# A change to a kernel

A Trainium2 kernel in Tile for eight cores. Each change is traced through the code before it is run; then its result is given, and at the end why.

## The inputs

From the reference program:

~~~python
kernel_name = 'mk_adaln_d1_jaxref_r8_ef8d47'
~~~

The reference program's inputs, by name, type and shape, before any split over the cores:

~~~text
L0_attn_x: bfloat16 [16, 256, 128]
L0_attn_inW_f: bfloat16 [512, 128]
L0_attn_convW_f: bfloat16 [256, 1, 4]
L0_attn_convB_f: bfloat16 [256]
L0_attn_xpW_f: bfloat16 [40, 256]
L0_attn_dtW_f: bfloat16 [256, 8]
L0_attn_dtB_f: bfloat16 [256]
L0_attn_Alog_f: bfloat16 [256, 16]
L0_attn_Dp_f: bfloat16 [256]
L0_attn_outW_f: bfloat16 [128, 256]
L0_attn_inW_b: bfloat16 [512, 128]
L0_attn_convW_b: bfloat16 [256, 1, 4]
L0_attn_convB_b: bfloat16 [256]
L0_attn_xpW_b: bfloat16 [40, 256]
L0_attn_dtW_b: bfloat16 [256, 8]
L0_attn_dtB_b: bfloat16 [256]
L0_attn_Alog_b: bfloat16 [256, 16]
L0_attn_Dp_b: bfloat16 [256]
L0_attn_outW_b: bfloat16 [128, 256]
L0_ffn_router_w: bfloat16 [8, 128]
L0_ffn_w1: bfloat16 [8, 128, 256]
L0_ffn_w2: bfloat16 [8, 256, 128]
L0_c: bfloat16 [16, 128]
L0_wmod: bfloat16 [128, 768]
~~~

## The kernel

This version passes the check below. Lines that stand in the diff are not repeated here, as marked.

~~~python
from concourse import mybir
import concourse.bass as bass
AF = mybir.ActivationFunctionType
ALU = mybir.AluOpType
# ... lines 5 to 11 stand in the diff
def kernel(tc, ins, outs):
    nc = tc.nc
    I = {k[3:]: v for k, v in ins.items()}
    out = outs[0]
    S = ("f", "b")
    W = lambda name, s: I[f"attn_{name}_{s}"]
    with tc.sbuf_pool(name="const", bufs=1) as cp, \
            tc.sbuf_pool(name="work", bufs=1) as wp, \
            tc.tile_pool(name="scratch", bufs=1, space=bass.MemoryType.DRAM) as dp, \
            tc.tile_pool(name="psum", bufs=2, space=bass.MemoryType.PSUM) as pp:
        def big(name):
            return pp.tile([128, 1024], F32, name=name, tag="big")
        def acc(name):
# ... lines 25 to 322 stand in the diff
                n = 0
                for i in range(2):
                    for c in range(2):
                        nc.tensor.matmul(ps[:, 128 * j:128 * j + 128],
# ... lines 327 to 333 stand in the diff
            mv2 = wp.tile([128, 2, 2], F32, name=f"mv2_{b}")
            for j in range(2):
                nc.vector.bn_stats(st2[:, j, :], x1[:, j, :])
                nc.vector.bn_aggr(mv2[:, j, :], st2[:, j, :])
            ve2 = wp.tile([128, 2], F32, name=f"ve2_{b}")
# ... lines 339 to 361 stand in the diff
            for j in range(2):
                nc.vector.max(mx[:, j, :], lg[:, j, :])
                nc.vector.max_index(ix[:, j, :], mx[:, j, :], lg[:, j, :])
            nc.vector.tensor_copy(ixf[:], ix[:, :, 0:2])
            dd = wp.tile([128, 2], F32, name=f"dd_{b}")
# ... lines 367 to 372 stand in the diff
            wf = wp.tile([128, 2, 2, 8], F32, name=f"wf_{b}")
            for j in range(2):
                for k in range(2):
                    nc.vector.tensor_scalar(wf[:, k, j, :], iota8[:], ixf[:, j, k:k + 1], ww[:, k, j:j + 1],
# ... lines 377 to 422 stand in the diff
~~~

## The check

Each version is built for the chip and then run in the instruction-level simulator with its race detector on. The run must end, and the outputs must be finite and agree with the reference within bounds. A version can fail by a data race, a semaphore race, a deadlock, NaN or inf, wrong values, a read of memory that it has not written, or a refusal by the build. The simulator fills memory that was never written with NaN and refuses most reads of bytes that still belong to an earlier tile. Tile gives a tile its slot at its first write; tiles of one tag take their slots in the order in which the code first writes them, while other ready work may be reordered; a deadlock over slots is found when the kernel is built.

## Change 1, to the kernel above

~~~diff
--- before.py
+++ after.py
@@ -5,7 +5,7 @@
 BF = mybir.dt.bfloat16
 F32 = mybir.dt.float32
 U32 = mybir.dt.uint32
-LAG = 4
+LAG = 5
 def input_shard_spec():
     ax = ("core_a", "core_b", "hbm")
     return {"L0_attn_x": (ax, None, None), "L0_c": (ax, None)}
@@ -25,298 +25,367 @@
             return pp.tile([128, 512], F32, name=name, tag="acc")
         def misc(name):
             return pp.tile([128, 512], F32, name=name, tag="misc")
+        def k1(shape, dt, name):
+            return wp.tile(shape, dt, name=name, tag="k1", bufs=14)
+        rowsA = cp.tile([6, 128], BF, name="rowsA")
+        rowsB = cp.tile([8, 128], BF, name="rowsB")
         x_sb = cp.tile([128, 4, 128], BF, name="x_sb")
-        for b in range(2):
-            nc.sync.dma_start(out=x_sb[:, 2 * b:2 * b + 2, :],
-                              in_=I["attn_x"][b, :, :].rearrange("(p j) d -> p j d", j=2))
-        rows = cp.tile([14, 128], BF, name="rows")
-        nc.scalar.dma_start(out=rows[12:14, :], in_=I["c"][:, :])
+        cw = cp.tile([128, 4, 4], BF, name="cw")
         wmod = cp.tile([128, 768], BF, name="wmod")
-        nc.scalar.dma_start(out=wmod[:], in_=I["wmod"][:, :])
-        cw = cp.tile([128, 4, 4], BF, name="cw")
-        inw = {}
-        for i, s in enumerate(S):
-            nc.scalar.dma_start(out=cw[:, 2 * i:2 * i + 2, :],
-                                in_=W("convW", s)[:, :, :].rearrange("(c p) o k -> p c (o k)", p=128))
-            inw[s] = cp.tile([128, 4, 128], BF, name=f"inw_{s}")
+        al = cp.tile([128, 4, 16], BF, name="al")
+        inw, xpn, dtn, own = {}, {}, {}, {}
+        for s in S:
+            inw[s] = k1([128, 4, 128], BF, f"inw_{s}")
+            xpn[s] = cp.tile([40, 256], BF, name=f"xpn_{s}")
+            dtn[s] = cp.tile([128, 2, 8], BF, name=f"dtn_{s}")
+            own[s] = cp.tile([128, 256], BF, name=f"own_{s}")
+        def ld_cw(eng, i):
+            eng.dma_start(out=cw[:, 2 * i:2 * i + 2, :],
+                          in_=W("convW", S[i])[:, :, :].rearrange("(c p) o k -> p c (o k)", p=128))
+        def ld_row(eng, t, r, ap):
+            eng.dma_start(out=t[r:r + 2, :], in_=ap.rearrange("(c p) -> c p", c=2))
+        def ld_inw(s):
             nc.sync.dma_start(out=inw[s][:], in_=W("inW", s)[:, :].rearrange("(c p) d -> p c d", p=128))
-        for i, s in enumerate(S):
-            for j, nm in enumerate(("convB", "dtB", "Dp")):
-                r = i * 6 + j * 2
-                nc.sync.dma_start(out=rows[r:r + 2, :], in_=W(nm, s)[:].rearrange("(c p) -> c p", c=2))
-        xpn, dtn, alog, own = {}, {}, {}, {}
-        al = cp.tile([128, 4, 16], BF, name="al")
-        for i, s in enumerate(S):
-            xpn[s] = cp.tile([40, 256], BF, name=f"xpn_{s}")
+        def ld_small(i):
+            s = S[i]
             nc.sync.dma_start(out=xpn[s][:], in_=W("xpW", s)[:, :])
-            dtn[s] = cp.tile([128, 2, 8], BF, name=f"dtn_{s}")
             nc.sync.dma_start(out=dtn[s][:], in_=W("dtW", s)[:, :].rearrange("(c p) r -> p c r", p=128))
-            nc.sync.dma_start(out=al[:, 2 * i:2 * i + 2, :],
-                              in_=W("Alog", s)[:, :].rearrange("(c p) n -> p c n", p=128))
+            nc.sync.dma_start(out=al[:, 2 * i:2 * i + 2, :], in_=W("Alog", s)[:, :].rearrange("(c p) n -> p c n", p=128))
+        nc.sync.dma_start(out=x_sb[:].rearrange("p (b j) d -> p b (j d)", b=2),
+                          in_=I["attn_x"][:, :, :].rearrange("b (p j) d -> p b (j d)", j=2))
+        ld_cw(nc.scalar, 0)
+        ld_inw("f")
+        nc.gpsimd.dma_start(out=rowsA[4:6, :], in_=I["c"][:, :])
+        nc.sync.dma_start(out=wmod[:], in_=I["wmod"][:, :])
+        ld_row(nc.gpsimd, rowsA, 0, W("convB", "f")[:])
+        ld_row(nc.gpsimd, rowsA, 2, W("dtB", "f")[:])
+        ld_small(0)
+        ld_cw(nc.sync, 1)
+        ld_inw("b")
+        ld_small(1)
+        for r, (nm, s) in enumerate((("convB", "b"), ("dtB", "b"), ("Dp", "f"), ("Dp", "b"))):
+            ld_row(nc.sync, rowsB, 2 * r, W(nm, s)[:])
         for s in S:
-            own[s] = cp.tile([128, 256], BF, name=f"own_{s}")
             nc.sync.dma_start(out=own[s][:], in_=W("outW", s)[:, :])
         rw = cp.tile([8, 128], BF, name="rw")
         nc.sync.dma_start(out=rw[:], in_=I["ffn_router_w"][:, :])
         w1 = cp.tile([128, 8, 256], BF, name="w1")
-        nc.sync.dma_start(out=w1[:], in_=I["ffn_w1"][:, :, :].rearrange("e d f -> d e f"))
-        w2 = cp.tile([128, 8, 2, 128], BF, name="w2")
-        for e in range(8):
-            nc.sync.dma_start(out=w2[:, e, :, :], in_=I["ffn_w2"][e, :, :].rearrange("(c p) d -> p c d", p=128))
+        w2 = cp.tile([128, 16, 128], BF, name="w2")
         ones = cp.tile([128, 128], F32, name="ones")
         nc.vector.memset(ones[:], 1.0)
-        ident = cp.tile([128, 128], BF, name="ident")
-        identf = cp.tile([128, 128], F32, name="identf")
-        nc.gpsimd.affine_select(ident[:], ones[:], pattern=[[1, 128]], compare_op=ALU.is_equal,
-                                fill=0.0, base=0, channel_multiplier=-1)
-        nc.gpsimd.affine_select(identf[:], ones[:], pattern=[[1, 128]], compare_op=ALU.is_equal,
-                                fill=0.0, base=0, channel_multiplier=-1)
-        iota8 = cp.tile([128, 8], F32, name="iota8")
-        nc.gpsimd.iota(iota8[:], pattern=[[1, 8]], base=0, channel_multiplier=0,
-                       allow_small_or_imprecise_dtypes=True)
-        nhalf = cp.tile([128, 4], F32, name="nhalf")
-        nc.vector.memset(nhalf[:], -0.5)
+        warm = wp.tile([128, 512], BF, name="warm", tag="h_", bufs=3)
+        nc.vector.memset(warm[:], 0.0)
         hpad = cp.tile([128, 2, 262], BF, name="hpad")
         nc.vector.memset(hpad[:, :, 0:3], 0.0)
         nc.vector.memset(hpad[:, :, 259:262], 0.0)
-        diagc = cp.tile([128, 4, 4, 128], BF, name="diagc", tag="p4", bufs=4)
-        for i in range(2):
-            nc.gpsimd.affine_select(diagc[:, 2 * i:2 * i + 2, :, :].rearrange("p a k e -> p (a k) e"),
+        nhalf = cp.tile([128, 4], F32, name="nhalf")
+        nc.vector.memset(nhalf[:], -0.5)
+        ident = cp.tile([128, 128], BF, name="ident")
+        identf = cp.tile([128, 128], F32, name="identf")
+        for t in (ident, identf):
+            nc.gpsimd.affine_select(t[:], ones[:], pattern=[[1, 128]], compare_op=ALU.is_equal,
+                                    fill=0.0, base=0, channel_multiplier=-1)
+        pw = big("ps_warm")
+        for _ in range(10):
+            nc.tensor.matmul(pw[:, 0:512], lhsT=warm[:, 0:128], rhs=warm[:], start=True, stop=True)
+        diagc = {}
+        def mk_diagc(i):
+            diagc[i] = wp.tile([128, 2, 4, 128], BF, name=f"diagc{i}", tag="k2", bufs=2)
+            nc.gpsimd.affine_select(diagc[i][:].rearrange("p a k e -> p (a k) e"),
                                     cw[:, 2 * i:2 * i + 2, :].rearrange("p a k -> p (a k)").unsqueeze(2).to_broadcast([128, 8, 128]),
                                     pattern=[[0, 8], [1, 128]], compare_op=ALU.is_equal,
                                     fill=0.0, base=0, channel_multiplier=-1)
-        wmodf = cp.tile([128, 768], F32, name="wmodf", tag="p4", bufs=4)
-        nc.vector.tensor_copy(wmodf[:], wmod[:])
+        mk_diagc(0)
+        st = wp.tile([128, 4, 6], F32, name="st")
+        mv = wp.tile([128, 4, 2], F32, name="mv")
+        ve = wp.tile([128, 4], F32, name="ve")
+        rstd = wp.tile([128, 4], F32, name="rstd")
+        for j in range(4):
+            nc.vector.bn_stats(st[:, j, :], x_sb[:, j, :])
+            nc.vector.bn_aggr(mv[:, j, :], st[:, j, :])
+        nc.vector.tensor_scalar_add(ve[:], mv[:, :, 1], 1e-5)
+        nc.gpsimd.tensor_tensor(rstd[:], ve[:], nhalf[:], ALU.pow)
+        A = cp.tile([128, 4, 16], F32, name="A")
+        def mk_A(i):
+            ea = wp.tile([128, 32], F32, name=f"ea{i}")
+            nc.scalar.activation(ea[:], al[:, 2 * i:2 * i + 2, :].rearrange("p a n -> p (a n)"), AF.Exp)
+            nc.vector.tensor_scalar_mul(A[:, 2 * i:2 * i + 2, :].rearrange("p a n -> p (a n)"), ea[:], -1.0)
+        vecA = cp.tile([128, 4], F32, name="vecA")
+        vecB = cp.tile([128, 8], F32, name="vecB")
+        csil = cp.tile([128, 2], F32, name="csil")
         ps = misc("ps_rows")
-        nc.tensor.matmul(ps[:, 0:14], lhsT=rows[:], rhs=ident[0:14, 0:14], start=True, stop=True)
-        vec = cp.tile([128, 12], F32, name="vec")
-        csil = cp.tile([128, 2], F32, name="csil")
-        nc.scalar.activation(csil[:], ps[:, 12:14], AF.Silu)
-        nc.vector.tensor_copy(vec[:], ps[:, 0:12])
-        convB = lambda i, c: vec[:, 6 * i + c:6 * i + c + 1]
-        dtB = lambda i, c: vec[:, 6 * i + 2 + c:6 * i + 3 + c]
-        Dp = lambda i, c: vec[:, 6 * i + 4 + c:6 * i + 5 + c]
+        nc.tensor.matmul(ps[:, 0:6], lhsT=rowsA[:], rhs=ident[0:6, 0:6], start=True, stop=True)
+        nc.scalar.activation(csil[:], ps[:, 4:6], AF.Silu)
+        nc.vector.tensor_copy(vecA[:], ps[:, 0:4])
+        convB = lambda i, c: vecA[:, c:c + 1] if i == 0 else vecB[:, c:c + 1]
+        dtB = lambda i, c: vecA[:, 2 + c:3 + c] if i == 0 else vecB[:, 2 + c:3 + c]
+        Dp = lambda i, c: vecB[:, 4 + 2 * i + c:5 + 2 * i + c]
+        cs3 = cp.tile([128, 3, 2], BF, name="cs3")
+        cr = wp.tile([128, 2, 2], F32, name="cr")
+        nc.vector.tensor_copy(cs3[:, 0, :], csil[:])
+        nc.vector.tensor_sub(cr[:, 0, :], csil[:], cs3[:, 0, :])
+        nc.vector.tensor_copy(cs3[:, 1, :], cr[:, 0, :])
+        nc.vector.tensor_sub(cr[:, 1, :], cr[:, 0, :], cs3[:, 1, :])
+        nc.vector.tensor_copy(cs3[:, 2, :], cr[:, 1, :])
         ps = misc("ps_mod")
         for j in range(6):
-            nc.tensor.matmul(ps[:, 2 * j:2 * j + 2], lhsT=wmodf[:, 128 * j:128 * j + 128], rhs=csil[:],
-                             start=True, stop=True)
+            for k in range(3):
+                nc.tensor.matmul(ps[:, 2 * j:2 * j + 2], lhsT=wmod[:, 128 * j:128 * j + 128], rhs=cs3[:, k, :],
+                                 start=(k == 0), stop=(k == 2))
         mod = cp.tile([128, 12], F32, name="mod")
         nc.vector.tensor_copy(mod[:], ps[:, 0:12])
         sc1 = cp.tile([128, 4], F32, name="sc1")
         nc.vector.tensor_scalar_add(sc1[:, 0:2], mod[:, 2:4], 1.0)
-        nc.vector.tensor_scalar_add(sc1[:, 2:4], mod[:, 8:10], 1.0)
         sa = lambda b: mod[:, b:b + 1]
         sb = lambda b: mod[:, 6 + b:7 + b]
-        gt = cp.tile([128, 3, 4], F32, name="gt")
-        gates = cp.tile([128, 4], F32, name="gates")
-        for i, col in enumerate((4, 10)):
-            g = mod[:, col:col + 2]
-            sl = slice(2 * i, 2 * i + 2)
-            nc.vector.tensor_scalar(gt[:, 0, sl], g, 0.0, 2.0, ALU.is_ge, ALU.mult)
-            nc.vector.tensor_scalar(gt[:, 0, sl], gt[:, 0, sl], -1.0, None, ALU.add)
-            nc.vector.tensor_mul(gt[:, 1, sl], g, gt[:, 0, sl])
-            nc.vector.tensor_scalar(gt[:, 1, sl], gt[:, 1, sl], 0.25, None, ALU.max)
-            nc.vector.tensor_mul(gates[:, sl], gt[:, 1, sl], gt[:, 0, sl])
-        st = wp.tile([128, 4, 6], F32, name="st")
-        mv = wp.tile([128, 4, 2], F32, name="mv")
-        for j in range(4):
-            nc.vector.bn_stats(st[:, j, :], x_sb[:, j, :])
-            nc.vector.bn_aggr(mv[:, j, :], st[:, j, :])
-        ve = wp.tile([128, 4], F32, name="ve")
-        rstd = wp.tile([128, 4], F32, name="rstd")
-        nc.vector.tensor_scalar_add(ve[:], mv[:, :, 1], 1e-5)
-        nc.gpsimd.tensor_tensor(rstd[:], ve[:], nhalf[:], ALU.pow)
-        xh = wp.tile([128, 4, 128], BF, name="xh")
-        for j in range(4):
-            nc.vector.tensor_scalar(xh[:, j, :], x_sb[:, j, :], mv[:, j, 0:1], rstd[:, j:j + 1],
-                                    ALU.subtract, ALU.mult)
-        ps = acc("ps_xT")
-        for j in range(4):
-            nc.tensor.matmul(ps[:, 128 * j:128 * j + 128], lhsT=xh[:, j, :], rhs=ident[:], start=True, stop=True)
-        for b in range(2):
-            nc.vector.tensor_scalar(hpad[:, b, 3:259].rearrange("p (t j) -> p j t", j=2),
-                                    ps[:, 256 * b:256 * b + 256].rearrange("p (j t) -> p j t", j=2),
-                                    sc1[:, b:b + 1], sa(b), ALU.mult, ALU.add)
         cxw, zw, xpT, dtT = {}, {}, {}, {}
-        for i, s in enumerate(S):
-            cxw[s] = cp.tile([128, 2, 4, 128], BF, name=f"cxw_{s}", tag="p4", bufs=4)
-            pb = big("ps_cx")
-            for c in range(2):
-                nc.tensor.matmul(pb[:, 512 * c:512 * c + 512], lhsT=inw[s][:, c, :],
-                                 rhs=diagc[:, 2 * i + c, :, :].rearrange("p k e -> p (k e)"), start=True, stop=True)
-            nc.scalar.copy(cxw[s][:, 0, :, :].rearrange("p k e -> p (k e)"), pb[:, 0:512])
-            nc.vector.tensor_copy(cxw[s][:, 1, :, :].rearrange("p k e -> p (k e)"), pb[:, 512:1024])
+        def prep_conv(i):
+            s = S[i]
+            cxw[s] = cp.tile([128, 2, 4, 128], BF, name=f"cxw_{s}")
+            for c in range(2):
+                ps = acc("ps_cx")
+                nc.tensor.matmul(ps[:], lhsT=inw[s][:, c, :], rhs=diagc[i][:, c, :, :].rearrange("p k e -> p (k e)"),
+                                 start=True, stop=True)
+                (nc.scalar.copy if c == 0 or i == 1 else nc.vector.tensor_copy)(
+                    cxw[s][:, c, :, :].rearrange("p k e -> p (k e)"), ps[:])
+        def prep_small(i):
+            s = S[i]
+            xpT[s] = cp.tile([128, 2, 48], BF, name=f"xpT_{s}")
+            dtT[s] = cp.tile([8, 256], BF, name=f"dtT_{s}")
+            nc.vector.memset(xpT[s][:, :, 24:32], 0.0)
+            ps = misc("ps_xp")
+            for c in range(2):
+                nc.tensor.matmul(ps[:, 40 * c:40 * c + 40], lhsT=xpn[s][:, 128 * c:128 * c + 128],
+                                 rhs=ident[0:40, 0:40], start=True, stop=True)
+            for c in range(2):
+                nc.tensor.matmul(ps[0:8, 128 + 128 * c:256 + 128 * c], lhsT=dtn[s][:, c, :], rhs=ident[:],
+                                 start=True, stop=True)
+            pv = ps[:, 0:80].rearrange("p (c e) -> p c e", c=2)
+            nc.scalar.copy(xpT[s][:, :, 0:24], pv[:, :, 0:24])
+            nc.scalar.copy(xpT[s][:, :, 32:48], pv[:, :, 24:40])
+            nc.scalar.copy(dtT[s][:], ps[0:8, 128:384])
+        def prep_z(s):
             zw[s] = cp.tile([128, 256], BF, name=f"zw_{s}")
             ps = misc("ps_zw")
             for c in range(2):
                 nc.tensor.matmul(ps[:, 128 * c:128 * c + 128], lhsT=inw[s][:, 2 + c, :], rhs=ident[:],
                                  start=True, stop=True)
             nc.scalar.copy(zw[s][:], ps[:, 0:256])
-            xpT[s] = cp.tile([128, 2, 40], BF, name=f"xpT_{s}")
-            dtT[s] = cp.tile([8, 256], BF, name=f"dtT_{s}")
-            ps = misc("ps_xp")
-            for c in range(2):
-                nc.tensor.matmul(ps[:, 40 * c:40 * c + 40], lhsT=xpn[s][:, 128 * c:128 * c + 128],
-                                 rhs=ident[0:40, 0:40], start=True, stop=True)
-            for c in range(2):
-                nc.tensor.matmul(ps[0:8, 128 + 128 * c:256 + 128 * c], lhsT=dtn[s][:, c, :], rhs=ident[:],
-                                 start=True, stop=True)
-            nc.vector.tensor_copy(xpT[s][:].rearrange("p c e -> p (c e)"), ps[:, 0:80])
-            nc.scalar.copy(dtT[s][:], ps[0:8, 128:384])
-        u, sz = {}, {}
-        for i, s in enumerate(S):
+        mk_A(0)
+        prep_conv(0)
+        prep_small(0)
+        def ln1(b):
+            xh = wp.tile([128, 2, 128], BF, name=f"xh{b}")
+            for j in range(2):
+                q = 2 * b + j
+                nc.vector.tensor_scalar(xh[:, j, :], x_sb[:, q, :], mv[:, q, 0:1], rstd[:, q:q + 1],
+                                        ALU.subtract, ALU.mult)
+            ps = misc("ps_xT")
+            for j in range(2):
+                nc.tensor.matmul(ps[:, 128 * j:128 * j + 128], lhsT=xh[:, j, :], rhs=ident[:], start=True, stop=True)
+            nc.vector.tensor_scalar(hpad[:, b, 3:259].rearrange("p (t j) -> p j t", j=2),
+                                    ps[:, 0:256].rearrange("p (j t) -> p j t", j=2),
+                                    sc1[:, b:b + 1], sa(b), ALU.mult, ALU.add)
+        u, sz, delta, duT, dtt, dB, cbc = {}, {}, {}, {}, {}, {}, {}
+        for s in S:
+            for c in range(2):
+                u[s, c] = cp.tile([128, 512], BF, name=f"u_{s}{c}")
+                delta[s, c] = cp.tile([128, 512], F32, name=f"delta_{s}{c}")
+                sz[s, c] = cp.tile([128, 512], BF, name=f"sz_{s}{c}")
+        def st_u(i, b):
+            s = S[i]
             for c in range(2):
                 ps = acc("ps_u")
                 for k in range(4):
                     o = k if s == "f" else 6 - k
-                    nc.tensor.matmul(ps[:], lhsT=cxw[s][:, c, k, :], rhs=hpad[:, :, o:o + 256],
+                    nc.tensor.matmul(ps[:, 0:256], lhsT=cxw[s][:, c, k, :], rhs=hpad[:, b, o:o + 256],
                                      start=(k == 0), stop=(k == 3))
-                u[s, c] = cp.tile([128, 512], BF, name=f"u_{s}{c}")
-                nc.scalar.activation(u[s, c][:], ps[:], AF.Silu, bias=convB(i, c))
-        Bt, dtt, cbc = {}, {}, {}
-        for i, s in enumerate(S):
-            ps = misc("ps_dt")
-            for c in range(2):
-                nc.tensor.matmul(ps[0:8, :], lhsT=xpT[s][:, c, 0:8], rhs=u[s, c][:], start=(c == 0), stop=(c == 1))
-            dtt[s] = cp.tile([8, 512], BF, name=f"dtt_{s}")
-            nc.vector.tensor_copy(dtt[s][:], ps[0:8, :])
+                nc.scalar.activation(u[s, c][:, 256 * b:256 * b + 256], ps[:, 0:256], AF.Silu, bias=convB(i, c))
+        def st_proj(i, b, split):
+            s = S[i]
+            ub = [u[s, c][:, 256 * b:256 * b + 256] for c in range(2)]
+            ps = misc("ps_dc")
+            for c in range(2):
+                nc.tensor.matmul(ps[0:48, 0:256], lhsT=xpT[s][:, c, :], rhs=ub[c], start=(c == 0), stop=(c == 1))
+            dtt[s, b] = cp.tile([8, 256], BF, name=f"dtt_{s}{b}")
+            nc.vector.tensor_copy(dtt[s, b][:], ps[0:8, 0:256])
+            ct = cp.tile([48, 256], BF, name=f"ct_{s}{b}")
+            nc.vector.tensor_copy(ct[32:48, :], ps[32:48, 0:256])
+            cd = dp.tile([16, 256], BF, name=f"cd_{s}{b}")
+            nc.sync.dma_start(out=cd[:], in_=ct[32:48, :])
+            cbc[s, b] = cp.tile([128, 16, 256], BF, name=f"cbc_{s}{b}", tag="cbc", bufs=3)
+            for g in range(split):
+                n = 16 // split
+                nc.sync.dma_start(out=cbc[s, b][:, n * g:n * g + n, :],
+                                  in_=cd[n * g:n * g + n, :].unsqueeze(0).to_broadcast([128, n, 256]))
             ps = misc("ps_B")
-            for tb in range(4):
+            for k in range(2):
                 for c in range(2):
-                    nc.tensor.matmul(ps[:, 16 * tb:16 * tb + 16], lhsT=u[s, c][:, 128 * tb:128 * tb + 128],
+                    nc.tensor.matmul(ps[:, 16 * k:16 * k + 16], lhsT=ub[c][:, 128 * k:128 * k + 128],
                                      rhs=xpT[s][:, c, 8:24], start=(c == 0), stop=(c == 1))
-            Bt[s] = cp.tile([128, 4, 16], BF, name=f"Bt_{s}")
-            nc.vector.tensor_copy(Bt[s][:].rearrange("p a n -> p (a n)"), ps[:, 0:64])
-            ps = acc("ps_C")
-            for c in range(2):
-                nc.tensor.matmul(ps[0:16, :], lhsT=xpT[s][:, c, 24:40], rhs=u[s, c][:], start=(c == 0), stop=(c == 1))
-            ct = cp.tile([16, 512], BF, name=f"ct_{s}")
-            nc.vector.tensor_copy(ct[:], ps[0:16, :])
-            cd = dp.tile([16, 512], BF, name=f"cd_{s}")
-            nc.sync.dma_start(out=cd[:], in_=ct[:])
-            for b in range(2):
-                cbc[s, b] = cp.tile([128, 16, 256], BF, name=f"cbc_{s}{b}", tag="cbc", bufs=3)
-                nc.sync.dma_start(out=cbc[s, b][:],
-                                  in_=cd[:, 256 * b:256 * b + 256].unsqueeze(0).to_broadcast([128, 16, 256]))
-        for i, s in enumerate(S):
-            for c in range(2):
-                ps = acc("ps_z")
+            Bt = cp.tile([128, 2, 16], BF, name=f"Bt_{s}{b}")
+            nc.vector.tensor_copy(Bt[:].rearrange("p a n -> p (a n)"), ps[:, 0:32])
+            for k in range(2):
+                dB[s, 2 * b + k] = cp.tile([128, 16, 128], BF, name=f"dB_{s}{2 * b + k}", tag="dB", bufs=6)
+            for g in range(split):
+                n = 16 // split
+                for k in range(2):
+                    nc.gpsimd.affine_select(dB[s, 2 * b + k][:, n * g:n * g + n, :],
+                                            Bt[:, k, n * g:n * g + n].unsqueeze(2).to_broadcast([128, n, 128]),
+                                            pattern=[[0, n], [1, 128]], compare_op=ALU.is_equal,
+                                            fill=0.0, base=0, channel_multiplier=-1)
+        def st_delta(i, b):
+            s = S[i]
+            for c in range(2):
+                ps = acc("ps_v")
+                nc.tensor.matmul(ps[:, 0:256], lhsT=dtT[s][:, 128 * c:128 * c + 128], rhs=dtt[s, b][:],
+                                 start=True, stop=True)
+                nc.scalar.activation(delta[s, c][:, 256 * b:256 * b + 256], ps[:, 0:256], AF.Softplus, bias=dtB(i, c))
+        def st_du(i, b, eng):
+            s = S[i]
+            duT[s, b] = cp.tile([128, 2, 256], BF, name=f"duT_{s}{b}")
+            du = []
+            for c in range(2):
+                d = wp.tile([128, 256], BF, name=f"du{c}", tag=f"du{c}", bufs=2)
+                eng.tensor_mul(d[:], delta[s, c][:, 256 * b:256 * b + 256], u[s, c][:, 256 * b:256 * b + 256])
+                du.append(d)
+            ps = misc("ps_duT")
+            for c in range(2):
+                for k in range(2):
+                    nc.tensor.matmul(ps[:, 256 * k + 128 * c:256 * k + 128 * c + 128],
+                                     lhsT=du[c][:, 128 * k:128 * k + 128], rhs=ident[:], start=True, stop=True)
+            nc.vector.tensor_copy(duT[s, b][:].rearrange("p a d -> p (a d)"), ps[:])
+        def st_z(s):
+            for c in range(2):
+                ps = misc("ps_z")
                 nc.tensor.matmul(ps[:], lhsT=zw[s][:, 128 * c:128 * c + 128], rhs=hpad[:, :, 3:259],
                                  start=True, stop=True)
-                sz[s, c] = cp.tile([128, 512], BF, name=f"sz_{s}{c}")
                 nc.scalar.activation(sz[s, c][:], ps[:], AF.Silu)
-        delta, duT = {}, {}
-        for i, s in enumerate(S):
-            for c in range(2):
-                ps = acc("ps_v")
-                nc.tensor.matmul(ps[:], lhsT=dtT[s][:, 128 * c:128 * c + 128], rhs=dtt[s][:], start=True, stop=True)
-                delta[s, c] = cp.tile([128, 512], F32, name=f"delta_{s}{c}")
-                nc.scalar.activation(delta[s, c][:], ps[:], AF.Softplus, bias=dtB(i, c))
-        for i, s in enumerate(S):
-            du = [None, None]
-            for c in range(2):
-                du[c] = cp.tile([128, 512], BF, name=f"du_{s}{c}")
-                nc.vector.tensor_mul(du[c][:], delta[s, c][:], u[s, c][:])
-            duT[s] = cp.tile([128, 4, 256], BF, name=f"duT_{s}")
-            for h in range(2):
-                ps = misc("ps_duT")
-                for k in range(2):
-                    tb = 2 * h + k
-                    for c in range(2):
-                        nc.tensor.matmul(ps[:, 256 * k + 128 * c:256 * k + 128 * c + 128],
-                                         lhsT=du[c][:, 128 * tb:128 * tb + 128], rhs=ident[:], start=True, stop=True)
-                nc.vector.tensor_copy(duT[s][:, 2 * h:2 * h + 2, :].rearrange("p a d -> p (a d)"), ps[:])
-        ea = cp.tile([128, 64], F32, name="ea")
-        nc.scalar.activation(ea[:], al[:].rearrange("p a n -> p (a n)"), AF.Exp)
-        A = cp.tile([128, 4, 16], F32, name="A")
-        nc.vector.tensor_scalar_mul(A[:].rearrange("p a n -> p (a n)"), ea[:], -1.0)
-        dB = {}
-        for s in S:
-            for b in range(2):
-                for k in range(2):
-                    tb = 2 * b + k
-                    dB[s, tb] = cp.tile([128, 16, 128], BF, name=f"dB_{s}{tb}", tag="dB", bufs=6)
-                    nc.gpsimd.affine_select(dB[s, tb][:], Bt[s][:, tb, :].unsqueeze(2).to_broadcast([128, 16, 128]),
-                                            pattern=[[0, 16], [1, 128]], compare_op=ALU.is_equal,
-                                            fill=0.0, base=0, channel_multiplier=-1)
-        dgD = cp.tile([128, 4, 128], BF, name="dgD")
-        for i in range(2):
-            for c in range(2):
-                nc.vector.tensor_scalar(dgD[:, 2 * i + c, :], ident[:], Dp(i, c), None, ALU.mult)
-        owT = cp.tile([128, 2, 2, 2, 128], BF, name="owT")
-        hga = cp.tile([128, 2], F32, name="hga")
-        nc.vector.tensor_scalar_mul(hga[:], gates[:, 0:2], 0.5)
         for b in range(2):
-            for i, s in enumerate(S):
-                ows = wp.tile([128, 256], BF, name=f"ows{b}{i}")
-                nc.vector.tensor_scalar(ows[:], own[s][:], hga[:, b:b + 1], None, ALU.mult)
-                ps = misc("ps_ow")
-                for c in range(2):
-                    nc.tensor.matmul(ps[:, 128 * c:128 * c + 128], lhsT=ows[:, 128 * c:128 * c + 128], rhs=ident[:],
-                                     start=True, stop=True)
-                nc.scalar.copy(owT[:, b, i, :, :].rearrange("p c o -> p (c o)"), ps[:, 0:256])
-        gbb = cp.tile([128, 2, 128], F32, name="gbb")
+            ln1(b)
+            st_u(0, b)
+            st_proj(0, b, 4 if b == 0 else 1)
         for b in range(2):
-            dg = wp.tile([128, 128], F32, name=f"dg{b}")
-            nc.vector.tensor_scalar(dg[:], identf[:], gates[:, 2 + b:3 + b], None, ALU.mult)
-            ps = misc("ps_gb")
-            nc.tensor.matmul(ps[:, 0:128], lhsT=ones[:], rhs=dg[:], start=True, stop=True)
-            nc.scalar.copy(gbb[:, b, :], ps[:, 0:128])
-        rT = cp.tile([128, 8], F32, name="rT")
-        ps = misc("ps_rT")
-        nc.tensor.matmul(ps[:, 0:8], lhsT=rw[:], rhs=ident[0:8, 0:8], start=True, stop=True)
-        nc.vector.tensor_copy(rT[:], ps[:, 0:8])
+            st_delta(0, b)
+            st_du(0, b, nc.vector)
         groups = [(i, c, g) for i in range(2) for c in range(2) for g in range(4)]
         dA, yps, yg = {}, {}, {}
-        order = []
-        for q in range(16 + LAG):
-            if q < 16:
-                order.append((q, 0))
-            if q >= LAG:
-                order.append((q - LAG, 1))
+        dgD = cp.tile([128, 4, 128], BF, name="dgD")
         cnt = [0]
+        def exps(q):
+            i, c, g = groups[q]
+            s = S[i]
+            t = wp.tile([128, 2, 4, 256], F32, name="dA", tag="dA", bufs=LAG + 2)
+            dA[q] = t
+            rc = 0 if s == "f" else 255
+            nc.vector.memset(t[:, :, :, rc:rc + 1], 0.0)
+            lo = 1 if s == "f" else 0
+            src = delta[s, c][:].rearrange("p (b t) -> p b t", b=2)
+            for bs in ((slice(0, 1), slice(1, 2)) if q == 0 else (slice(0, 2),)):
+                for k in range(4):
+                    nc.scalar.activation(t[:, bs, k, lo:lo + 255], src[:, bs, lo:lo + 255], AF.Exp,
+                                         scale=A[:, 2 * i + c, 4 * g + k:4 * g + k + 1])
         def scan_group(q, b):
             i, c, g = groups[q]
             s = S[i]
-            if b == 0:
-                t = wp.tile([128, 2, 4, 256], F32, name="dA", tag="dA", bufs=LAG + 2)
-                dA[q] = t
-                rc = 0 if s == "f" else 255
-                nc.vector.memset(t[:, :, :, rc:rc + 1], 0.0)
-                lo = 1 if s == "f" else 0
-                src = delta[s, c][:].rearrange("p (b t) -> p b t", b=2)
-                for k in range(4):
-                    nc.scalar.activation(t[:, :, k, lo:lo + 255], src[:, :, lo:lo + 255], AF.Exp,
-                                         scale=A[:, 2 * i + c, 4 * g + k:4 * g + k + 1])
             t = dA[q]
             pb = big("ps_dbu")
             pv = pb[:].rearrange("p (n t) -> p n t", n=4)
             for h in range(2):
                 for k in range(2):
-                    tb = 2 * b + k
                     nc.tensor.matmul(pv[:, 2 * h:2 * h + 2, 128 * k:128 * k + 128],
-                                     lhsT=duT[s][:, tb, 128 * c:128 * c + 128],
-                                     rhs=dB[s, tb][:, 4 * g + 2 * h:4 * g + 2 * h + 2, :], start=True, stop=True)
-            h_ = wp.tile([128, 1024], BF, name="h_", tag="h_", bufs=4)
+                                     lhsT=duT[s, b][:, k, 128 * c:128 * c + 128],
+                                     rhs=dB[s, 2 * b + k][:, 4 * g + 2 * h:4 * g + 2 * h + 2, :], start=True, stop=True)
+            h_ = wp.tile([128, 1024], BF, name="h_", tag="h_", bufs=3)
             a_ = t[:, b, :, :].rearrange("p n t -> p (n t)")
             if s == "f":
-                nc.vector.tensor_tensor_scan(h_[:], a_, pb[:], 0.0, ALU.mult, ALU.add)
+                nsp = 4 if (q, b) == (0, 0) else 1
+                for k in range(nsp):
+                    sl = slice(1024 // nsp * k, 1024 // nsp * (k + 1))
+                    nc.vector.tensor_tensor_scan(h_[:, sl], a_[:, sl], pb[:, sl], 0.0, ALU.mult, ALU.add)
             else:
                 nc.vector.tensor_tensor_scan(h_[:, ::-1], a_[:, ::-1], pb[:, ::-1], 0.0, ALU.mult, ALU.add)
             hc = wp.tile([128, 1024], BF, name="hc", tag="hc", bufs=4)
             cnt[0] += 1
-            eng = nc.vector if (cnt[0] % 5 == 0 or cnt[0] == 32) else nc.gpsimd
+            eng = nc.vector if (cnt[0] in (3, 6, 9, 12, 17, 22, 27, 31, 32)) else nc.gpsimd
             eng.tensor_mul(hc[:], h_[:], cbc[s, b][:, 4 * g:4 * g + 4, :].rearrange("p n t -> p (n t)"))
             if g == 0:
                 yps[b] = acc("ps_y")
-                nc.tensor.matmul(yps[b][:, 0:256], lhsT=dgD[:, 2 * i + c, :], rhs=u[s, c][:, 256 * b:256 * b + 256],
-                                 start=True, stop=False)
             for k in range(4):
                 nc.tensor.matmul(yps[b][:, 0:256], lhsT=ident[:], rhs=hc[:, 256 * k:256 * k + 256],
-                                 start=False, stop=(g == 3 and k == 3))
+                                 start=(g == 0 and k == 0), stop=False)
             if g == 3:
+                nc.tensor.matmul(yps[b][:, 0:256], lhsT=dgD[:, 2 * i + c, :], rhs=u[s, c][:, 256 * b:256 * b + 256],
+                                 start=False, stop=True)
                 yg[b, i, c] = wp.tile([128, 256], BF, name=f"yg{b}{i}{c}")
                 nc.vector.tensor_mul(yg[b, i, c][:], yps[b][:, 0:256], sz[s, c][:, 256 * b:256 * b + 256])
+        gates = cp.tile([128, 4], F32, name="gates")
+        owT = cp.tile([128, 2, 2, 2, 128], BF, name="owT")
+        gbb = cp.tile([128, 2, 128], F32, name="gbb")
+        rT = cp.tile([128, 8], F32, name="rT")
+        iota8 = cp.tile([128, 8], F32, name="iota8")
+        def bg_rows():
+            nc.sync.dma_start(out=w1[:], in_=I["ffn_w1"][:, :, :].rearrange("e d f -> d e f"))
+            nc.sync.dma_start(out=w2[:], in_=I["ffn_w2"][:, :, :].rearrange("e (c p) d -> p (e c) d", p=128))
+            ps = misc("ps_rowsB")
+            nc.tensor.matmul(ps[:, 0:8], lhsT=rowsB[:], rhs=ident[0:8, 0:8], start=True, stop=True)
+            nc.scalar.copy(vecB[:], ps[:, 0:8])
+            mk_diagc(1)
+            mk_A(1)
+        def bg_w():
+            prep_conv(1)
+            prep_z("f")
+            prep_z("b")
+            prep_small(1)
+        def bg_dgD():
+            for i in range(2):
+                for c in range(2):
+                    nc.vector.tensor_scalar(dgD[:, 2 * i + c, :], ident[:], Dp(i, c), None, ALU.mult)
+        def bg_u():
+            st_u(1, 0)
+            st_u(1, 1)
+            st_z("f")
+            st_z("b")
+        def bg_proj(b):
+            st_proj(1, b, 1)
+        def bg_delta():
+            for b in range(2):
+                st_delta(1, b)
+            for b in range(2):
+                st_du(1, b, nc.vector)
+        def bg_out():
+            nc.vector.tensor_scalar_add(sc1[:, 2:4], mod[:, 8:10], 1.0)
+            gt = wp.tile([128, 3, 4], F32, name="gt")
+            for i, col in enumerate((4, 10)):
+                g = mod[:, col:col + 2]
+                sl = slice(2 * i, 2 * i + 2)
+                nc.vector.tensor_scalar(gt[:, 0, sl], g, 0.0, 2.0, ALU.is_ge, ALU.mult)
+                nc.vector.tensor_scalar(gt[:, 0, sl], gt[:, 0, sl], -1.0, None, ALU.add)
+                nc.vector.tensor_mul(gt[:, 1, sl], g, gt[:, 0, sl])
+                nc.vector.tensor_scalar(gt[:, 1, sl], gt[:, 1, sl], 0.25, None, ALU.max)
+                nc.vector.tensor_mul(gates[:, sl], gt[:, 1, sl], gt[:, 0, sl])
+            hga = wp.tile([128, 2], F32, name="hga")
+            nc.vector.tensor_scalar_mul(hga[:], gates[:, 0:2], 0.5)
+            for b in range(2):
+                for i, s in enumerate(S):
+                    ows = wp.tile([128, 256], BF, name="ows", tag="ows", bufs=2)
+                    nc.vector.tensor_scalar(ows[:], own[s][:], hga[:, b:b + 1], None, ALU.mult)
+                    ps = misc("ps_ow")
+                    for c in range(2):
+                        nc.tensor.matmul(ps[:, 128 * c:128 * c + 128], lhsT=ows[:, 128 * c:128 * c + 128],
+                                         rhs=ident[:], start=True, stop=True)
+                    nc.scalar.copy(owT[:, b, i, :, :].rearrange("p c o -> p (c o)"), ps[:, 0:256])
+            for b in range(2):
+                dg = wp.tile([128, 128], F32, name="dg", tag="ows", bufs=2)
+                nc.vector.tensor_scalar(dg[:], identf[:], gates[:, 2 + b:3 + b], None, ALU.mult)
+                ps = misc("ps_gb")
+                nc.tensor.matmul(ps[:, 0:128], lhsT=ones[:], rhs=dg[:], start=True, stop=True)
+                nc.scalar.copy(gbb[:, b, :], ps[:, 0:128])
+            ps = misc("ps_rT")
+            nc.tensor.matmul(ps[:, 0:8], lhsT=rw[:], rhs=ident[0:8, 0:8], start=True, stop=True)
+            nc.scalar.copy(rT[:], ps[:, 0:8])
+            nc.gpsimd.iota(iota8[:], pattern=[[1, 8]], base=0, channel_multiplier=0,
+                           allow_small_or_imprecise_dtypes=True)
         def tail(b):
             ps = misc("ps_o")
             for j in range(2):
@@ -327,7 +396,7 @@
                                          lhsT=yg[b, i, c][:].rearrange("p (t j) -> p j t", j=2)[:, j, :],
                                          rhs=owT[:, b, i, c, :], start=(n == 0), stop=(n == 3))
                         n += 1
-            x1 = wp.tile([128, 2, 128], F32, name=f"x1_{b}")
+            x1 = k1([128, 2, 128], F32, f"x1_{b}")
             nc.vector.tensor_add(x1[:].rearrange("p j d -> p (j d)"), ps[:, 0:256],
                                  x_sb[:, 2 * b:2 * b + 2, :].rearrange("p j d -> p (j d)"))
             st2 = wp.tile([128, 2, 6], F32, name=f"st2_{b}")
@@ -339,23 +408,47 @@
             rs2 = wp.tile([128, 2], F32, name=f"rs2_{b}")
             nc.vector.tensor_scalar_add(ve2[:], mv2[:, :, 1], 1e-5)
             nc.gpsimd.tensor_tensor(rs2[:], ve2[:], nhalf[:, 0:2], ALU.pow)
-            xh2 = wp.tile([128, 2, 128], F32, name=f"xh2_{b}")
+            yield
+            xh2 = k1([128, 2, 128], F32, f"xh2_{b}")
             for j in range(2):
                 nc.vector.tensor_scalar(xh2[:, j, :], x1[:, j, :], mv2[:, j, 0:1], rs2[:, j:j + 1],
                                         ALU.subtract, ALU.mult)
             ps = misc("ps_hT")
             for j in range(2):
                 nc.tensor.transpose(ps[:, 128 * j:128 * j + 128], xh2[:, j, :], identf[:])
-            h2f = wp.tile([128, 256], F32, name=f"h2f_{b}")
+            h2f = k1([128, 256], F32, f"h2f_{b}")
             h2 = wp.tile([128, 256], BF, name=f"h2_{b}")
             nc.vector.tensor_scalar(h2[:], ps[:, 0:256], sc1[:, 2 + b:3 + b], sb(b), ALU.mult, ALU.add)
             nc.scalar.activation(h2f[:], ps[:, 0:256], AF.Identity, scale=sc1[:, 2 + b:3 + b], bias=sb(b))
+            yield
+            gl = {}
+            def e1(e):
+                ps = (misc, acc)[e % 2 if b == 1 else 0]("ps_e1")
+                for c in range(2):
+                    nc.tensor.matmul(ps[:, 256 * c:256 * c + 256], lhsT=w1[:, e, 128 * c:128 * c + 128], rhs=h2[:],
+                                     start=True, stop=True)
+                gl[e] = k1([128, 2, 256], BF, "gl")
+                nc.scalar.activation(gl[e][:].rearrange("p c t -> p (c t)"), ps[:], AF.Gelu)
+            oe = wp.tile([128, 2, 8, 128], BF, name=f"oe_{b}", tag="oe", bufs=1)
+            def e2(hf, j):
+                ps = (misc("ps_e2") if b == 0 else big("ps_e2"))
+                for e in range(4 * hf, 4 * hf + 4):
+                    for c in range(2):
+                        o = 128 * (e % 4)
+                        nc.tensor.matmul(ps[:, o:o + 128], lhsT=gl[e][:, c, 128 * j:128 * j + 128],
+                                         rhs=w2[:, 2 * e + c, :], start=(c == 0), stop=(c == 1))
+                nc.vector.tensor_mul(oe[:, j, 4 * hf:4 * hf + 4, :],
+                                     ps[:, 0:512].rearrange("p (e d) -> p e d", e=4),
+                                     we[:, j, 4 * hf:4 * hf + 4].unsqueeze(2).to_broadcast([128, 4, 128]))
             ps = misc("ps_r")
             for j in range(2):
                 nc.tensor.matmul(ps[:, 8 * j:8 * j + 8], lhsT=h2f[:, 128 * j:128 * j + 128], rhs=rT[:],
                                  start=True, stop=True)
             lg = wp.tile([128, 2, 8], F32, name=f"lg_{b}")
             nc.vector.tensor_copy(lg[:].rearrange("p j e -> p (j e)"), ps[:, 0:16])
+            e1(0)
+            e1(1)
+            yield
             mx = wp.tile([128, 2, 8], F32, name=f"mx_{b}")
             ix = wp.tile([128, 2, 8], U32, name=f"ix_{b}")
             ixf = wp.tile([128, 2, 2], F32, name=f"ixf_{b}")
@@ -367,6 +460,9 @@
             nc.vector.tensor_sub(dd[:], mx[:, :, 0], mx[:, :, 1])
             th = wp.tile([128, 2], F32, name=f"th_{b}")
             nc.scalar.activation(th[:], dd[:], AF.Tanh, scale=0.5)
+            e1(2)
+            e1(3)
+            yield
             ww = wp.tile([128, 2, 2], F32, name=f"ww_{b}")
             nc.vector.tensor_scalar(ww[:, 0, :], th[:], 0.5, 0.5, ALU.mult, ALU.add)
             nc.vector.tensor_scalar(ww[:, 1, :], th[:], -0.5, 0.5, ALU.mult, ALU.add)
@@ -377,46 +473,52 @@
                                             ALU.is_equal, ALU.mult)
             we = wp.tile([128, 2, 8], F32, name=f"we_{b}")
             nc.vector.tensor_add(we[:], wf[:, 0, :, :], wf[:, 1, :, :])
-            oe = cp.tile([128, 2, 8, 128], BF, name=f"oe_{b}", tag="p4", bufs=4)
-            for hf in range(2):
-                gl = {}
-                for e in range(4 * hf, 4 * hf + 4):
-                    ps = misc("ps_e1")
-                    for c in range(2):
-                        nc.tensor.matmul(ps[:, 256 * c:256 * c + 256], lhsT=w1[:, e, 128 * c:128 * c + 128], rhs=h2[:],
-                                         start=True, stop=True)
-                    gl[e] = wp.tile([128, 2, 256], BF, name="gl", tag="gl", bufs=6)
-                    nc.scalar.activation(gl[e][:].rearrange("p c t -> p (c t)"), ps[:], AF.Gelu)
-                pb = big("ps_e2")
-                for j in range(2):
-                    for e in range(4 * hf, 4 * hf + 4):
-                        for c in range(2):
-                            o = 512 * j + 128 * (e % 4)
-                            nc.tensor.matmul(pb[:, o:o + 128], lhsT=gl[e][:, c, 128 * j:128 * j + 128],
-                                             rhs=w2[:, e, c, :], start=(c == 0), stop=(c == 1))
-                for j in range(2):
-                    nc.vector.tensor_mul(oe[:, j, 4 * hf:4 * hf + 4, :],
-                                         pb[:, 512 * j:512 * j + 512].rearrange("p (e d) -> p e d", e=4),
-                                         we[:, j, 4 * hf:4 * hf + 4].unsqueeze(2).to_broadcast([128, 4, 128]))
+            e1(4)
+            e1(5)
+            e2(0, 0)
+            e2(0, 1)
+            yield
+            e1(6)
+            e1(7)
+            e2(1, 0)
+            e2(1, 1)
+            yield
             ps = misc("ps_f")
             for j in range(2):
                 for e in range(8):
                     nc.tensor.matmul(ps[:, 128 * j:128 * j + 128], lhsT=ident[:], rhs=oe[:, j, e, :],
                                      start=(e == 0), stop=(e == 7))
-            ft = wp.tile([128, 2, 128], F32, name=f"ft_{b}")
+            ft = k1([128, 2, 128], F32, f"ft_{b}")
             nc.vector.tensor_mul(ft[:], ps[:, 0:256].rearrange("p (j d) -> p j d", j=2),
                                  gbb[:, b, :].unsqueeze(1).to_broadcast([128, 2, 128]))
             mine = wp.tile([128, 256], BF, name=f"mine_{b}")
             nc.vector.tensor_add(mine[:], ft[:].rearrange("p j d -> p (j d)"), x1[:].rearrange("p j d -> p (j d)"))
-            every = cp.tile([128, 8, 256], BF, name=f"every{b}", tag="p4", bufs=4)
+            every = wp.tile([128, 8, 256], BF, name=f"every{b}", tag="every", bufs=1)
             with tc.collective(replica_groups=[list(range(8))], shared_outs=[every[:]], sems=1) as cc:
                 (recv,) = cc.sems
                 cc.remote_dma_broadcast_einops(every[:], mine[:], remote_sem=recv, repeat="R p f -> S p R f")
                 cc.wait_inc(recv, 16, acquire=[every[:]])
             nc.sync.dma_start(out=out[:, :, :].rearrange("(r b) (p j) d -> b p r (j d)", b=2, j=2)[b],
                               in_=every[:])
-        for q, b in order:
-            scan_group(q, b)
-            if (q, b) == (15, 0):
-                tail(0)
-        tail(1)
+            yield
+        bg = {0: bg_rows, 1: bg_w, 2: bg_u, 3: lambda: (bg_proj(0), bg_dgD()), 4: lambda: (bg_proj(1), bg_delta()),
+              9: bg_out}
+        t0 = None
+        exps(0)
+        for q in range(16 + LAG):
+            if q + 1 < 16:
+                exps(q + 1)
+            if q < 16:
+                scan_group(q, 0)
+            if q >= LAG:
+                scan_group(q - LAG, 1)
+            if q in bg:
+                bg[q]()
+            if q == 15:
+                t0 = tail(0)
+            if t0 is not None:
+                next(t0, None)
+        for _ in t0:
+            pass
+        for _ in tail(1):
+            pass
~~~

### Trace

1. The hunks, in order.
   - `LAG` goes from 4 to 5.
   - The loads are rewritten: `rowsA`, `rowsB` and `k1` tiles (14 bufs); `w2` becomes `[128, 16, 128]`; a `warm` tile; `diagc` in tag `k2`; `wmod` is multiplied by a three-way BF split `cs3`.
   - Preparation becomes helpers: `prep_conv`, `prep_small`, `prep_z`, `ln1`, `st_u`, `st_proj`, `st_delta`, `st_du`, `st_z`.
   - `scan_group` loses its exponentials to `exps`, and the `dgD` matmul moves from the `g == 0` opening to the `g == 3` closing.
   - Background helpers `bg_*` appear, run from a dictionary keyed by `q`.
   - `tail` becomes a generator; x1, xh2, h2f, gl and ft go to `k1`, `oe` and `every` to their own tags. The closing loop is rewritten.

2. SBUF space. Does the build still fit?
   - The large const tiles are `cbc` 3×8192 = 24576, `dB` 6×4096 = 24576, `delta` 8192, `u` 4096, `sz` 4096, `cxw` 4096, `duT` 4096, `w1` and `w2` 8192. With the rest, const comes to about 101342 bytes with small tiles rounded to 32.
   - Work has `dA` 7×8192 = 57344, `k1` 14×1024 = 14336, `hc` 8192, `h_` 6144, `k2` 4096, `yg` 4096, `oe` 4096, `every` 4096, `du` 2048, and xh, ows, h2 and mine at 1024 each. Small tiles add about 1920, so about 110464.
   - The total is about 211806 against about 208 KiB, the usable size the Trainium skill's SBUF page gives. It fits by about 1.2 KB.

3. PSUM space. `big` is 4096 bytes, two banks, times 2; `acc` and `misc` are one bank each, times 2. That is 4+2+2 = 8 banks, all of PSUM, with no new tag.

4. `acc` slots. Can `yps` and the background work block each other?
   - `yps[0]` is open for q = 0..3, 4..7 and so on; `yps[1]` for q = 5..8, 9..12 and so on, since `LAG` is 5.
   - At q = 1, 2 and 4 the background takes `acc` for `ps_cx`, `ps_u` and `ps_v` while only `yps[0]` is held, so one slot rotates.
   - At q = 5 `yps[1]` takes the second slot; `bg_out` at 9 and `tail(0)` use `misc` only, because `e % 2 if b == 1 else 0` gives 0.
   - At q = 8 the new `yps[0]` takes the slot released after q = 7. No cycle appears, provided each group can close, which needs the `dgD` matmul at `g == 3`.

5. That closing matmul: who writes `dgD` before it is read?
   - The tile is made by `dgD = cp.tile([128, 4, 128], BF, name="dgD")`. The only writes are in `bg_dgD`: `nc.vector.tensor_scalar(dgD[:, 2 * i + c, :], ident[:], Dp(i, c), ...)`.
   - The only call is `3: lambda: (bg_proj(0), bg_dgD())`.
   - The loop body runs `exps(q + 1)`, then `scan_group(q, 0)`, then `scan_group(q - LAG, 1)`, then `if q in bg: bg[q]()`. The background of a trip follows its scan.
   - Trip q = 0: `groups[0] = (0, 0, 0)`, g = 0, no use of `dgD`; `bg_rows` then fills `vecB`. Trip 1: g = 1, then `bg_w`. Trip 2: g = 2, then `bg_u`, which fills `sz`.
   - Trip 3: `groups[3] = (0, 0, 3)`, so `g == 3` holds. `scan_group(3, 0)` issues `nc.tensor.matmul(yps[b][:, 0:256], lhsT=dgD[:, 2 * i + c, :], ...)` with index 0. `bg_dgD()` is called only after that returns.
   - So the read stands in the code before every write of `dgD`. Could the scheduler put the write first? Dependencies are taken from the traced access history, so the later write is a write after the read and must wait for it. Nothing makes the read wait for the write.
   - The tile gets its slot at its first write, so the read meets a tile with no contents. This holds on every schedule.

6. Later closings. At q = 7 `scan_group(7, 0)` reads `dgD` index 1, after `bg_dgD` at 3; batch 1 first closes at q = 8. Only the first read, at q = 3, precedes the write.

7. The other moved values at q = 3. `yg` multiplies by `sz["f", 0]`, written by `st_z("f")` at q = 2. `Dp` reads `vecB`, written at q = 0. Both are in order; `dgD` alone is late.

8. `dA`. `exps(q + 1)` runs ahead by one, and batch 1 reads `dA[q - 5]`. At q = 5, `exps(6)` writes the seventh tile while 0..5 are live, and `LAG + 2` = 7. At q = 6, `exps(7)` takes the slot of `dA[0]`, last read by `scan_group(0, 1)` at q = 5. That closes.

9. `cbc` and `dB`. `bg_proj(1)` at q = 4 needs a fourth `cbc` with 3 slots, and the seventh and eighth `dB` with 6. Their oldest tiles are last read in `scan_group(7, 0)`, whose work does not need the new ones. Since other ready work may go ahead of a tile awaiting a slot, this does not form a cycle by itself.

10. `k1` and `w2`. Two `inw`, then x1, xh2, h2f, eight `gl` and ft make 14 for `tail(0)`; `tail(1)` reuses released ones. `w2[:, 2 * e + c, :]` matches the `(e c)` load. `xpT` columns 24:32 are zeroed by the memset; `ct` is written and read on partitions 32:48 only. Nothing fails here.

11. Weighing. The space and slot questions close. The read of `dgD` in `scan_group(3, 0)` ahead of `bg_dgD()` is certain and first. An error at the build over the missing slot, or NaN in the accumulation, would be other faces of the same fault. The forecast is a read of memory that was never written.

Verdict before the run: it reads memory that it has not written, or goes out of bounds (chance of passing: 4 in 100).

### Result

The version read memory that it had not written, or went out of bounds.

~~~text
concourse.bass_interp.WorkerFailure: Worker process crashed during simulation: 1 (exit code 1), 2 (exit code 1), 3 (exit code 1), 4 (exit code 1), 5 (exit code 1), 6 (exit code 1), 7 (exit code 1), 8 (exit code 1)
Worker 1 raised RuntimeError: Attempt to read data for sbuf tensor dgD_380 (id: 78) accessed memory that's uninitialized
(The other workers' errors are in this exception's `raised`, and on stderr.)
~~~

## Trying a fix

Step 5 of the trace found this fault: the uninitialized SBUF tensor `dgD_380` (id: 78) is the `dgD` tile, read at q = 3 before `bg_dgD()` writes it. Eight workers exited with code 1; the printed error is worker 1's. The repair must place the write after `bg_rows` and before trip 3.

~~~diff
--- before.py
+++ after.py
@@ -502,5 +502,5 @@
                               in_=every[:])
             yield
-        bg = {0: bg_rows, 1: bg_w, 2: bg_u, 3: lambda: (bg_proj(0), bg_dgD()), 4: lambda: (bg_proj(1), bg_delta()),
+        bg = {0: bg_rows, 1: bg_w, 2: lambda: (bg_dgD(), bg_u()), 3: lambda: bg_proj(0), 4: lambda: (bg_proj(1), bg_delta()),
               9: bg_out}
         t0 = None
~~~

Trip 2 writes all four `dgD` blocks from `vecB`, filled in trip 0, and `scan_group(3, 0)` reads index 0 in trip 3. The patch adds no tile, so the SBUF total and the eight PSUM banks stay as they were. The build had already passed its slot check. What remains is a fault behind the first read, mainly in `tail` or in the two collectives that share the one `every` slot; the traced order shows none. Chance of passing: 84 in 100.

The patched version passed the check.

The run confirms that writing `dgD` in trip 2 is enough for the check; the patched version was not run on a chip. The patch cures the fault and gives up only the place of the `dgD` writes after `bg_proj(0)`. "The repair must place the write after `bg_rows` and before trip 3" is too strict: a call in trip 3 ahead of `scan_group(3, 0)` would also stand before the read.

## Why change 1 failed

The check's text gives the rule: a read of memory that the version has not written fails. Tile takes dependencies from the traced order of accesses, so a write that stands later in the code can only be ordered after the read. Before the change, the `tensor_scalar` writes of `dgD` stood ahead of the loop over the scans. By this reading, a chip would multiply leftover SBUF bytes with `u` into `yps[0]`.

The trace in hindsight. Step 5 decided it, with the right cause, the right pair of lines and the right trip.

Step 2's total was given without all its terms. The patched version has the same tiles, and its pass settles that the space fits. It also settles the slot doubts of steps 4, 8 and 9, where step 9 leaned on reordering.

To carry over. When a setup write is moved into a helper called from a scheduled loop, find the first trip that reads the tile and check that the helper's call stands earlier in code order, including the order of calls inside one trip.
